# A change to a kernel

A Trainium2 kernel in Tile. Each change is traced through the code before it is run; then its result is given, and at the end why.

## The inputs

From the reference program:

~~~python
kernel_name = 'mk_recurrent_d2_jaxref_r8_9585d6'
~~~

The reference program's inputs, by name, type and shape:

~~~text
L0_attn_x: float32 [4, 512, 128]
L0_attn_Wq: float32 [128, 1024]
L0_attn_Wk: float32 [128, 1024]
L0_attn_Wv: float32 [128, 1024]
L0_attn_Wo: float32 [1024, 128]
L0_attn_betas: float32 [1, 16, 1, 64]
L0_attn_memory0: float32 [1, 16, 64, 64]
L0_attn_z0: float32 [1, 16, 1, 64]
L0_ffn_Wr: float32 [128, 8]
L0_ffn_Wg: float32 [8, 128, 64]
L0_ffn_Wu: float32 [8, 128, 64]
L0_ffn_Wd: float32 [8, 64, 128]
L0_ffn_Sg: float32 [128, 128]
L0_ffn_Su: float32 [128, 128]
L0_ffn_Sd: float32 [128, 128]
L0_ffn_expert_bias: float32 [8]
L1_attn_Wq: float32 [128, 128]
L1_attn_bq: float32 [128]
L1_attn_Wk: float32 [128, 128]
L1_attn_bk: float32 [128]
L1_attn_Wv: float32 [128, 128]
L1_attn_bv: float32 [128]
L1_attn_Wo: float32 [128, 128]
L1_attn_bo: float32 [128]
L1_attn_phase_modulators: float32 [16, 16]
L1_attn_interference_weights: float32 [16]
L1_ffn_wg1: float32 [128, 32]
L1_ffn_bg1: float32 [32]
L1_ffn_wg2: float32 [32, 8]
L1_ffn_w_in: float32 [8, 128, 256]
L1_ffn_w_out: float32 [8, 256, 128]
~~~

## The kernel

This version passes the check below. Parts that the changes do not touch are left out, as marked.

~~~python
import math
from contextlib import ExitStack
import numpy as np
import concourse.bass as bass
import concourse.tile as tile
from concourse import bass_isa, mybir
from concourse.masks import make_identity
from concourse._compat import with_exitstack
F32 = mybir.dt.float32
I32 = mybir.dt.int32
BF16 = mybir.dt.bfloat16
U32 = mybir.dt.uint32
# ... lines 13 to 15 left out
PSUM = bass.MemoryType.PSUM
P = 128
B, S, D = 4, 512, 128
NT = 16
EPS = 1e-5
H0, DK, LSEG = 16, 64, 64
NEG = -1e30
SUM_MIN, SUM_MAX = 1e-25, 1e30
CUT = 600.0
NE, F0 = 8, 64
HF, G1 = 256, 32
H1, D1, WL = 16, 8, 16
WC = 8
KERR = 2.7e-18 * 1000000.0
SCALE1 = 1.0 / math.sqrt(D1)
COS_IS_ONE = 2.0**-13
A = 0.325
# ... lines 33 to 40 left out
def channel_weights():
    s = LIMIT * np.cos((np.arange(161) + 0.5) * np.pi / 161)
    a = (1 - np.cos((np.arange(81) + 0.5) * np.pi / 81)) / 2
    parts = [np.exp(f * A * s) for f in (1, 2, 3)] + [s * s, s, np.ones_like(s)]
    c = np.linalg.lstsq(np.stack(parts, 1), np.exp(np.outer(s, a)), rcond=1e-15)[0]
    return np.polynomial.chebyshev.chebfit(2 * a - 1, c.T, POLY).T
def bc(ap, axis, n):
    shape = list(ap.shape)
    return ap.unsqueeze(axis).to_broadcast(shape[:axis] + [n] + shape[axis:])
class Kernel:
# ... lines 51 to 55 left out
    def load_first(self, pool, pool_attn):
# ... lines 57 to 60 left out
        self.wr = pool.tile([P, NE], F32, name="wr")
        nc.gpsimd.dma_start(out=self.wr, in_=i["L0_ffn_Wr"])
        self.ebias = pool.tile([P, NE], F32, name="ebias")
        nc.gpsimd.dma_start(out=self.ebias, in_=i["L0_ffn_expert_bias"].partition_broadcast(P))
        self.sg = pool.tile([P, 128], F32, name="sg")
        nc.gpsimd.dma_start(out=self.sg, in_=i["L0_ffn_Sg"])
        self.su = pool.tile([P, 128], F32, name="su")
        nc.gpsimd.dma_start(out=self.su, in_=i["L0_ffn_Su"])
        self.sd = pool.tile([P, D], F32, name="sd")
        nc.gpsimd.dma_start(out=self.sd, in_=i["L0_ffn_Sd"])
        self.wg = pool.tile([P, NE, F0], F32, name="wg")
        nc.sync.dma_start(out=self.wg, in_=i["L0_ffn_Wg"].rearrange("e d f -> d e f"))
        self.wu = pool.tile([P, NE, F0], F32, name="wu")
        nc.sync.dma_start(out=self.wu, in_=i["L0_ffn_Wu"].rearrange("e d f -> d e f"))
        self.wd = pool.tile([P, NE // 2, D], F32, name="wd")
# ... lines 76 to 89 left out
        be = i["L0_attn_betas"][0, :, 0].rearrange("(hp a p) v -> a p hp v", a=2, p=2)
# ... lines 91 to 97 left out
    def load_memory(self, pool):
# ... lines 99 to 106 left out
        for p in range(2):
            half = slice(p * 64, p * 64 + 64)
# ... lines 109 to 113 left out
        for a in range(2):
            half = self.cap[a * 64 : a * 64 + 64, a, :]
            nc.gpsimd.memset(half, CUT)
            nc.gpsimd.affine_select(
                out=half, in_=half, pattern=[[1, LSEG]], compare_op=ALU.is_ge, fill=NEG,
                base=0, channel_multiplier=-1,
            )
    def load_memory_any(self, pool):
# ... lines 122 to 125 left out
        for p in range(2):
            half = slice(p * 64, p * 64 + 64)
# ... lines 128 to 132 left out
        for p in range(2):
            half = self.mask[p * 64 : p * 64 + 64, :]
            nc.gpsimd.affine_select(
                out=half, in_=half, pattern=[[-1, LSEG]], compare_op=ALU.is_ge,
                fill=NEG, base=0, channel_multiplier=1,
            )
    def load_second_any(self, pool, keep):
        nc, i = self.nc, self.i
        for w in ("q", "k"):
# ... lines 142 to 149 left out
            for h in range(4):
                nc.gpsimd.dma_start(out=bt[h * 32 : h * 32 + D1, :], in_=bsrc[h])
            self.w1[w], self.b1[w] = t, bt
        self.wv = pool.tile([P, D], F32, name="l1wv")
        nc.sync.dma_start(out=self.wv, in_=i["L1_attn_Wv"])
        self.bv = pool.tile([P, D], F32, name="l1bv")
        nc.gpsimd.dma_start(out=self.bv, in_=i["L1_attn_bv"].partition_broadcast(P))
        self.w1["o"] = keep.tile([P, D], F32, name="l1wo")
        nc.sync.dma_start(out=self.w1["o"], in_=i["L1_attn_Wo"])
    def load_second(self, pool):
        nc, i = self.nc, self.i
        self.w1, self.b1, self.wt, self.bt = {}, {}, {}, {}
        for w in ("q", "k", "v"):
            self.w1[w] = pool.tile([P, D], F32, name=f"l1w{w}")
            nc.sync.dma_start(out=self.w1[w], in_=i[f"L1_attn_W{w}"])
            flat = pool.tile([P, D], F32, name=f"l1b{w}f")
            nc.gpsimd.dma_start(out=flat, in_=i[f"L1_attn_b{w}"].partition_broadcast(P))
            self.wt[w] = pool.tile([P, D], F32, name=f"l1w{w}t")
            self.bt[w] = pool.tile([P, D], F32, name=f"l1b{w}t")
            for to, src in ((self.wt[w], self.w1[w]), (self.bt[w], flat)):
                nc.gpsimd.tensor_copy(
                    to.rearrange("p (m r d) -> p m r d", m=4, r=4),
                    src.rearrange("p (r m d) -> p m r d", m=4, r=4),
                )
            if w != "v":
                self.b1[w] = pool.tile([P, 1], F32, name=f"l1b{w}")
                nc.gpsimd.dma_start(out=self.b1[w], in_=i[f"L1_attn_b{w}"].unsqueeze(1))
        self.b1["o"] = pool.tile([P, D], F32, name="l1bo")
        nc.gpsimd.dma_start(out=self.b1["o"], in_=i["L1_attn_bo"].partition_broadcast(P))
        self.pm = pool.tile([P, WL, H1], F32, name="pm")
        nc.gpsimd.dma_start(
            out=self.pm, in_=i["L1_attn_phase_modulators"].partition_broadcast(P)
        )
        self.iw = pool.tile([P, WL], F32, name="iw")
        nc.gpsimd.dma_start(
            out=self.iw, in_=i["L1_attn_interference_weights"].partition_broadcast(P)
        )
        self.pm_hw = pool.tile([P, 2], F32, name="pm_hw")
        self.iw_hw = pool.tile([P, 1], F32, name="iw_hw")
        phases = i["L1_attn_phase_modulators"].rearrange("w (q m o) -> o q w m", o=2, q=4)
        self.wo_rep = pool.tile([P, 4, D], F32, name="wo_rep")
        nc.gpsimd.memset(self.wo_rep, 0.0)
        wo = i["L1_attn_Wo"].rearrange("(q u d) f -> q d u f", u=4, q=4)
        for q in range(4):
            for o in range(2):
                rows = slice(o * 64 + q * WL, o * 64 + (q + 1) * WL)
                nc.gpsimd.dma_start(out=self.pm_hw[rows], in_=phases[o, q])
                nc.gpsimd.dma_start(
                    out=self.iw_hw[rows], in_=i["L1_attn_interference_weights"].unsqueeze(1)
                )
            for j in range(3):
                at = q * 32 + j * 9
                nc.sync.dma_start(out=self.wo_rep[at : at + D1], in_=wo[q])
    def load_experts(self, pool):
        nc, i = self.nc, self.i
        self.wg1 = pool.tile([P, G1], F32, name="wg1")
        nc.gpsimd.dma_start(out=self.wg1, in_=i["L1_ffn_wg1"])
        self.bg1 = pool.tile([G1, 1], F32, name="bg1")
        nc.gpsimd.dma_start(out=self.bg1, in_=i["L1_ffn_bg1"].unsqueeze(1))
        self.wg2 = pool.tile([G1, NE], F32, name="wg2")
        nc.gpsimd.dma_start(out=self.wg2, in_=i["L1_ffn_wg2"])
        self.w_in = pool.tile([P, NE, HF], F32, name="w_in")
        nc.sync.dma_start(out=self.w_in, in_=i["L1_ffn_w_in"].rearrange("e d h -> d e h"))
        self.w_out = pool.tile([P, NE, 2, D], F32, name="w_out")
        nc.sync.dma_start(
# ... lines 215 to 242 stand in the diff
        top = pool.tile([P, NT, 8], F32, name=f"top{layer}")
        idx = pool.tile([P, NT, 8], U32, name=f"idx{layer}")
        for n in range(NT):
            nc.vector.max(top[:, n, :], vals[:, n, :])
            nc.vector.max_index(idx[:, n, :], top[:, n, :], vals[:, n, :])
        idf = pool.tile([P, NT, 2], F32, name=f"idf{layer}")
        nc.vector.tensor_copy(idf, idx[:, :, 0:2])
        at = []
        for k in range(2):
            m = pool.tile([P, NT, NE], F32, name=f"at{layer}_{k}")
            nc.vector.tensor_tensor(
                m, bc(self.iota, 1, NT), bc(idf[:, :, k], 2, NE), ALU.is_equal
            )
            at.append(m)
        return top, at
    def pin(self, ins):
        return self.tc.keep_in_program_order(ins)
    def mm1(self, *args, **kw):
        return self.pin(self.nc.tensor.matmul(*args, **kw))
    def act1(self, *args, **kw):
# ... lines 263 to 335 stand in the diff
        self.sums0 = self.late.tile([P, 2, 2, 4], F32, name="sums0")
        nc.vector.memset(self.sums0, 1.0)
        with tc.tile_pool(name="a0", bufs=2) as pool, tc.tile_pool(
            name="a0p", bufs=1, space=PSUM
        ) as psum:
            nc.scalar.activation(self.gate, self.gate, AF.Sigmoid)
            gate2 = pool.tile([P, 4, 2, DK], F32, name="gate2", bufs=1)
            nc.vector.tensor_scalar(gate2, self.gate, -1.0, 1.0, ALU.mult, ALU.add)
            vone = []
            for k in range(3):
                t = pool.tile([P, 4, 2, DK + 1], F32, name=f"vone{k}", bufs=1)
                nc.gpsimd.memset(t[:, :, :, DK : DK + 1], 1.0)
                vone.append(t)
            qkv, attT, seg = {}, {}, {}
            def wide(name):
                return psum.tile([P, 2, S], F32, name=name, tag="w", bufs=3)
            def narrow(name):
                return psum.tile([P, S], F32, name=name, tag="t", bufs=2)
            def project(h):
                if h >= 2 * B:
                    return []
                qkv[h] = dst = [
                    pool.tile([P, 32, 64], F32, name=f"pj{h}_{wi}", tag=f"pj{wi}")
                    for wi in range(3)
                ]
                def chunk(wi, cq):
                    ps = narrow(f"pp{h}_{wi}_{cq}").rearrange("p (c k) -> p c k", c=4)
                    for c4 in range(4):
                        c = cq * 4 + c4
                        for p in range(2):
                            self.mm1(
                                ps[halves[p], c4, :],
                                lhsT=self.wqkv[wi][:, c * 64 : c * 64 + 64],
                                rhs=xnT[:, h * 2 + p, :], start=True, stop=True,
                            )
                    view = dst[wi].rearrange("d k (t c) -> d (k t) c", c=16)
                    self.act1(
                        view[:, :, cq * 4 : cq * 4 + 4], ps.rearrange("d c k -> d k c"), AF.Copy
# ... lines 374 to 380 left out
            def scores(n):
                q, k = blocks(n, 0), blocks(n, 1)
                ps = wide(f"sc{n}").rearrange("p x (hp c) -> p x hp c", hp=4)
                for hp in range(4):
                    for p in range(2):
                        two = slice(2 * hp, 2 * hp + 2)
                        self.mm1(
# ... lines 388 to 392 left out
                self.vec1(nc.vector.tensor_tensor(
                    e.rearrange("p x hp c -> p (x hp) c"),
                    ps.rearrange("p x hp c -> p (x hp) c"),
                    bc(self.cap.rearrange("p a j -> p (a j)"), 1, 8), ALU.min,
                ))
                self.act1(e, e, AF.Exp, scale=1.0 / math.sqrt(DK))
# ... lines 399 to 439 left out
            def memory(n):
                mz, sq = self.mz[(n % 8 + 1) % 2 + 1 if n % 8 else 0], seg[n][0]
                ps = wide(f"mm{n}")
                for hp in range(4):
                    for a in range(2):
                        at = hp % 2 * 130
# ... lines 446 to 454 left out
            def update(n):
# ... lines 456 to 465 left out
                for p in range(2):
                    half = halves[p]
# ... lines 468 to 472 left out
                for p in range(2):
                    half = halves[p]
# ... lines 475 to 479 left out
            def attend(n):
                e, v = seg[n]["e"], vone[n % 3]
                ps = wide(f"dot{n}")
                for hp in range(4):
                    for p in range(2):
                        at = (hp % 2 * 2 + p) * (DK + 1)
# ... lines 486 to 489 left out
                sums = pool.tile([P, 2, 4], F32, name=f"rd{n}", tag="rd")
# ... lines 491 to 510 left out
            def output(h):
# ... lines 512 to 520 left out
                sg = pool.tile([P, 2, D], F32, name=f"sg{h}", tag="sg")
# ... lines 522 to 569 left out
    def ffn1(self, xnT, between=()):
        nc, tc = self.nc, self.tc
        between = list(between)
        g1 = self.top.tile([P, NT, D], F32, name="g1", tag="g")
        with tc.tile_pool(name="f1", bufs=1) as pool, tc.tile_pool(
            name="f1p", bufs=1, space=PSUM
        ) as psum:
            lp = psum.tile([P, NT, NE], F32, name="lp1", tag="lp")
            for b in range(B):
                pg = psum.tile([P, 4, P], F32, name=f"pgr{b}", tag="ph", bufs=3)
# ... lines 580 to 598 left out
            top, at = self.top_two(pool, pb, 1)
# ... lines 600 to 602 left out
            nc.vector.tensor_add(gw, gw, at[1])
            acc = pool.tile([P, NT, D], F32, name="acc1")
            done = None
            for b in range(B):
                toks = xnT[:, b * 4 : b * 4 + 4, :]
                for e in range(NE):
# ... lines 609 to 611 left out
                    h = pool.tile([P, 2, 4, P], F32, name=f"h1_{b}_{e}", tag="h", bufs=3)
                    for c in range(2):
                        ph = psum.tile([P, 4, P], F32, name=f"ph{b}_{e}_{c}", tag="ph", bufs=3)
                        nc.tensor.matmul(
                            ph, lhsT=self.w_in[:, e, c * P : (c + 1) * P], rhs=toks,
# ... lines 617 to 619 left out
                    eo = psum.tile([P, 4, D], F32, name=f"eo1_{b}_{e}", tag="eo", bufs=3)
                    for k in range(4):
                        for c in range(2):
                            nc.tensor.matmul(
                                eo[:, k, :], lhsT=h[:, c, k, :], rhs=self.w_out[:, e, c, :],
                                start=(c == 0), stop=(c == 1),
                            )
                    for k in range(4):
                        n = b * 4 + k
                        if e == 0:
                            nc.vector.tensor_scalar_mul(
                                acc[:, n, :], eo[:, k, :], gw[:, n, e : e + 1]
                            )
                        else:
                            nc.vector.scalar_tensor_tensor(
                                acc[:, n, :], eo[:, k, :], gw[:, n, e : e + 1], acc[:, n, :],
                                ALU.mult, ALU.add,
                            )
            for b in range(B):
                nc.scalar.activation(
                    g1[:, b * 4 : b * 4 + 4, :], acc[:, b * 4 : b * 4 + 4, :], AF.Silu
                )
        return g1
    def cos_turns(self, out, turns, tmp):
        nc = self.nc
        nc.vector.tensor_scalar(tmp, turns, 0.25, MAGIC, ALU.add, ALU.add)
        nc.vector.scalar_tensor_tensor(tmp, tmp, MAGIC, turns, ALU.subtract, ALU.subtract)
        nc.scalar.activation(out, tmp, AF.Sin, bias=self.half_pi[: out.shape[0]], scale=-TWO_PI)
    def scales1(self, pool, keep):
        nc = self.nc
        nc.vector.tensor_scalar_mul(self.pm, self.pm, 1.0 / (2.0 * math.pi))
        tmp = pool.tile([P, WL, H1], F32, name="pmt")
        self.cos_turns(self.pm, self.pm, tmp)
        self.scl = keep.tile([P, H1, WL], F32, name="scl")
        nc.vector.scalar_tensor_tensor(
            self.scl.rearrange("p h w -> p w h"), self.pm, SCALE1, self.pm, ALU.mult, ALU.mult
        )
        nc.vector.tensor_scalar_mul(self.iw, self.iw, 1.0 / WL)
    def chebyshev(self, pool, a2, name):
        nc = self.nc
        rows, n = a2.shape
        t = pool.tile([rows, POLY + 1, n], F32, name=f"t{name}")
        nc.vector.memset(t[:, 0], 1.0)
        nc.vector.tensor_scalar_add(t[:, 1], a2, -1.0)
        for k in range(2, POLY + 1):
            nc.vector.scalar_tensor_tensor(
                t[:, k], t[:, 1], 2.0, t[:, k - 1], ALU.mult, ALU.mult
# ... lines 667 to 673 stand in the diff
        self.to_mix = keep.tile([P, 2, 2, 4, 32], F32, name="to_mix")
        nc.gpsimd.memset(self.to_mix, 0.0)
        self.diag = keep.tile([P, 4, 4], F32, name="diag")
        r = pool.tile([P, 1], F32, name="r")
        for q in range(4):
# ... lines 679 to 709 stand in the diff
            for k in range(POLY + 1):
                nc.gpsimd.memset(cw[:, j, k : k + 1], float(w[j, k]))
        a2 = pool.tile([P, H1 * WL], F32, name="a2")
        nc.vector.tensor_scalar_mul(a2, self.scl.rearrange("p h w -> p (h w)"), 2.0 / SCALE1)
        t = self.chebyshev(pool, a2, "hw")
        for x in range(2):
            own = pool.tile([P, POLY + 1], F32, name=f"own{x}")
            for j in range(3):
                sel = pool.tile([P, 1], F32, name=f"sel{x}_{j}")
                nc.vector.tensor_scalar(sel, r, 9.0 * j + 8.0, None, ALU.is_equal)
                if j == 0:
                    nc.vector.tensor_scalar_mul(own, cw[:, 3 * x], sel)
                else:
                    nc.vector.scalar_tensor_tensor(
                        own, cw[:, 3 * x + j], sel, own, ALU.mult, ALU.add
                    )
            acc = pool.tile([P, H1 * WL], F32, name=f"acc_{x}")
            nc.vector.tensor_scalar_mul(acc, t[:, 0], own[:, 0:1])
            for k in range(1, POLY + 1):
                nc.vector.scalar_tensor_tensor(
                    acc, t[:, k], own[:, k : k + 1], acc, ALU.mult, ALU.add
                )
            nc.vector.tensor_tensor(
                self.to_den[:, x], acc.rearrange("p (q u w) -> p u q w", u=4, q=4),
                bc(bc(of[32], 1, 4), 3, WL), ALU.mult,
# ... lines 735 to 740 left out
        nc.vector.scalar_tensor_tensor(b2, turns, 2.0, turns, ALU.mult, ALU.mult)
        t = self.chebyshev(pool, b2, "u")
        c = pool.tile([P, 6, 2], F32, name="c6")
        part = pool.tile([P, 6, 2], F32, name="c6p")
        for k in range(POLY + 1):
            nc.vector.tensor_tensor(
                part if k else c, bc(cw[:, :, k], 2, 2), bc(t[:, k], 1, 6), ALU.mult
            )
            if k:
                nc.vector.tensor_add(c, c, part)
        nc.vector.tensor_scalar(c, c, self.iw_hw, 1.0 / WL, ALU.mult, ALU.mult)
        for x in range(2):
            for j in range(3):
                ch = pool.tile([P, 2, 4], F32, name=f"ch{x}_{j}")
                nc.vector.tensor_tensor(
                    ch, bc(c[:, 3 * x + j], 2, 4), bc(of[WL], 1, 2), ALU.mult
                )
                nc.vector.tensor_copy(
                    self.to_mix[:, x, :, :, 9 * j : 9 * j + D1], bc(ch, 3, D1)
                )
    def begin1(self):
        nc, keep = self.nc, self.keep1
        self.bounds = keep.tile([P, 2 * B * H1 + 2], F32, name="bounds")
        self.feat = keep.tile([P, 16, ROWS1 + P], F32, name="feat")
        nc.gpsimd.memset(self.feat[:, :, ROWS1 - 1 : ROWS1], 1.0)
        self.sets1 = []
        for k in range(2):
            strip = keep.tile([P, 4, H1, STRIP], F32, name=f"strip{k}")
            nc.gpsimd.memset(strip, 0.0)
            nc.gpsimd.memset(strip[:, :, :, 26:27], 1.0)
            lin = keep.tile([P, 2, 4, 4, 32], F32, name=f"lin{k}")
            nc.gpsimd.memset(lin, 0.0)
            self.sets1.append((strip, lin))
# ... lines 774 to 777 left out
    def prepare1(self, b, xnT):
        nc, pool, psum = self.nc, self.a1q, self.a1qp
        toks = xnT[:, b * 4 : b * 4 + 4, :]
        strip, lin = self.sets1[b % 2]
        norms = self.bounds[:, 0 : 2 * B * H1].rearrange("p (a b h) -> p a b h", a=2, b=B)
        now = self.now1[b] = {"strip": strip, "lin": lin}
        def tokens(w):
# ... lines 785 to 792 left out
            def rest(ps):
# ... lines 794 to 820 left out
                for d in range(1, 5):
                    at = ROWS1 + 32 * (d - 1)
# ... lines 823 to 838 left out
        def project(w):
# ... lines 840 to 843 left out
            def rest(ps):
# ... lines 845 to 852 left out
                dram = now["parts" + w] = self.a1d.tile(
                    [H1, 2, 4, D1, S], BF16, name=f"{w}d{b}", tag=f"{w}d"
                )
                for k in range(3):
                    part = pool.tile([P, S], BF16, name=f"part{w}{b}_{k}", tag=f"part{k}")
                    nc.gpsimd.tensor_copy(part, t)
                    if k < 2:
                        left = pool.tile([P, S], F32, name=f"left{w}{b}_{k}", tag="left", bufs=2)
# ... lines 861 to 893 left out
    def operands1(self, b, m):
        nc, now = self.nc, self.now1[b]
# ... lines 896 to 901 left out
    def features1(self, b, m):
# ... lines 903 to 909 left out
        for d in range(1, 5):
            rows = slice(d * 32 - 32, d * 32)
# ... lines 912 to 915 left out
        now, psum = self.now1[b], self.a1p
# ... lines 917 to 930 left out
        psum = self.a1p
# ... lines 932 to 948 left out
        psum = self.a1p
# ... lines 950 to 971 left out
        nc, psum = self.nc, self.a1p
# ... lines 973 to 992 left out
        with tc.tile_pool(name="a1", bufs=2) as self.a1, tc.tile_pool(
            name="a1p", bufs=1, space=PSUM
        ) as self.a1p:
# ... lines 996 to 1027 left out
                    self.acc = psum.tile([P, S], F32, name=f"acc{b}_{m}", tag="acc")
# ... lines 1029 to 1118 left out
        with tc.tile_pool(name="a0c", bufs=2) as pool, tc.tile_pool(
            name="a0cp", bufs=2, space=PSUM
        ) as psum:
# ... lines 1122 to 1148 left out
                        sg = pool.tile([P, D], F32, name=f"sg{n}", tag="sg")
# ... lines 1150 to 1182 left out
        sc = psum.tile([P, 8, 64], F32, name=f"sc{name}", tag="sd")
# ... lines 1184 to 1255 left out
        dot = psum.tile([P, 4, 2, DK], F32, name=f"dot{name}", tag="sd")
# ... lines 1257 to 1274 left out
    def project1_any(self, xnT, keep):
        nc, tc = self.nc, self.tc
        self.qk = {}
        with tc.tile_pool(name="p1", bufs=1) as pool, tc.tile_pool(
            name="p1p", bufs=1, space=PSUM
        ) as psum:
            for w in ("q", "k"):
                t = keep.tile([P, 4, NT, P], F32, name=f"l1{w}T")
                for u in range(4):
                    for b in range(B):
# ... lines 1285 to 1289 left out
                        nc.scalar.activation(
                            t[:, u, b * 4 : b * 4 + 4, :], ps, AF.Identity,
                            bias=self.b1[w][:, u : u + 1],
# ... lines 1293 to 1305 left out
    def attn1_any(self, g1):
        nc, tc = self.nc, self.tc
        tag = "c"
        with tc.tile_pool(name=f"a1{tag}", bufs=2) as pool, tc.tile_pool(
# ... lines 1310 to 1328 left out
    def head1(self, pool, psum, name, n, b, h, comb):
        nc = self.nc
        u, rows = h // 4, slice((h % 4) * 32, (h % 4) * 32 + D1)
        ps = psum.tile([P, S], F32, name=f"s{name}", tag="s")
        nc.tensor.matmul(
            ps, lhsT=self.qk["q"][rows, u, n, :],
            rhs=self.qk["k"][rows, u, b * 4 : b * 4 + 4, :], start=True, stop=True,
        )
        acc = pool.tile([P, S], F32, name=f"acc{name}", tag="acc")
        for w0 in range(0, WL, WC):
            part = f"{name}_{w0}"
            ex = pool.tile([P, WC, S], F32, name=f"ex{part}", tag="ex", bufs=3)
            den = pool.tile([P, WC], F32, name=f"den{part}", tag="den")
            scl = self.scl[:, h, w0 : w0 + WC]
            nc.vector.tensor_tensor(ex, bc(ps, 1, WC), bc(scl, 2, S), ALU.mult)
            tu = pool.tile([P, WC, S], F32, name=f"tu{part}", tag="tu", bufs=1)
            tm = pool.tile([P, WC, S], F32, name=f"tm{part}", tag="tm", bufs=1)
            nc.scalar.activation(
                tu, ex, AF.Square, scale=math.sqrt(KERR / (2.0 * math.pi))
            )
            self.cos_turns(tu, tu, tm)
            nc.vector.tensor_mul(ex, ex, tu)
            nmx = pool.tile([P, WC], F32, name=f"nmx{part}", tag="nmxc")
            nc.vector.tensor_reduce(nmx, ex, AX.X, ALU.max, negate=True)
            for w in range(WC):
                nc.scalar.activation(
                    ex[:, w, :], ex[:, w, :], AF.Exp, bias=nmx[:, w : w + 1],
                    accum_out=den[:, w : w + 1],
                )
            nc.vector.reciprocal(den, den)
            nc.vector.tensor_mul(den, den, self.iw[:, w0 : w0 + WC])
            for w in range(WC):
                if w0 + w == 0:
                    nc.vector.tensor_scalar_mul(acc, ex[:, w, :], den[:, w : w + 1])
                else:
                    nc.vector.scalar_tensor_tensor(
                        acc, ex[:, w, :], den[:, w : w + 1], acc, ALU.mult, ALU.add
                    )
        pt = psum.tile([P, 4, P], F32, name=f"pt{name}", tag="pt")
        for k in range(4):
            nc.tensor.transpose(pt[:, k, :], acc[:, k * P : (k + 1) * P], self.ident)
        aT = pool.tile([P, 4, P], F32, name=f"aT{name}", tag="aT")
        nc.scalar.copy(aT, pt)
        pav = psum.tile([P, D1], F32, name=f"pav{name}", tag="o")
        for k in range(4):
            nc.tensor.matmul(
                pav, lhsT=aT[:, k, :],
                rhs=self.v[:, b * 4 + k, h * D1 : (h + 1) * D1],
                start=(k == 0), stop=(k == 3),
            )
        nc.vector.tensor_copy(comb[:, h * D1 : (h + 1) * D1], pav)
    def run(self):
        nc, tc, ctx = self.nc, self.tc, self.ctx
        self.top = ctx.enter_context(tc.tile_pool(name="top", bufs=1))
        self.eps = self.top.tile([P, 1], F32, name="eps")
        nc.vector.memset(self.eps, EPS)
        self.half_pi = self.top.tile([P, 1], F32, name="half_pi")
        nc.vector.memset(self.half_pi, math.pi / 2.0)
        self.ident = self.top.tile([P, P], F32, name="ident")
        make_identity(nc, self.ident)
        self.iota = self.top.tile([P, NE], F32, name="iota")
        nc.gpsimd.iota(
            self.iota, pattern=[[1, NE]], base=0, channel_multiplier=0,
            allow_small_or_imprecise_dtypes=True,
        )
        self.x = self.top.tile([P, NT, D], F32, name="x")
        late = self.late = ctx.enter_context(tc.tile_pool(name="late", bufs=1))
        with tc.tile_pool(name="wf1", bufs=1) as wf1:
# ... lines 1397 to 1413 stand in the diff
            ) as psum:
                xnT = self.layernorm(pool, psum, 1)
            second = ExitStack()
            keep, prep, prepp, dram = (
                tc.tile_pool(name="a1k", bufs=1, side="right"),
                tc.tile_pool(name="a1q", bufs=1, side="right"),
                tc.tile_pool(name="a1qp", bufs=1, space=PSUM, side="right"),
                tc.tile_pool(name="a1d", bufs=2, space=bass.MemoryType.DRAM),
            )
            self.keep1, self.a1q, self.a1qp, self.a1d = map(
                second.enter_context, (keep, prep, prepp, dram)
            )
            self.begin1()
            first = [
# ... lines 1428 to 1434 stand in the diff
        with tc.If(over > 0):
            self.run_any()
    def run_any(self):
        tc = self.tc
        with tc.tile_pool(name="wf1c", bufs=1) as wf1:
            self.load_experts(wf1)
# ... lines 1441 to 1451 stand in the diff
            ) as psum:
                xnT = self.layernorm(pool, psum, 3)
            g1 = self.ffn1(xnT)
        with tc.tile_pool(name="keep", bufs=1) as keep:
            with tc.tile_pool(name="l2c", bufs=1) as pool:
                self.load_second_any(pool, keep)
                self.project1_any(xnT, keep)
            self.attn1_any(g1)
@with_exitstack
def kernel_body(ctx: ExitStack, tc: tile.TileContext, ins: dict, out: bass.AP):
    Kernel(ctx, tc, ins, out).run()
_OUTS = [((4, 512, 128), "float32")]
def kernel(**inputs):
    import numpy as _np
    import concourse.bacc as _bacc
    from concourse.bass_utils import run_bass_kernel_spmd as _run
    nc = _bacc.Bacc("TRN2", target_bir_lowering=False, num_devices=1)
    arrays, args = {}, {}
    for name in inputs:
        a = _np.ascontiguousarray(inputs[name])
        arrays[f"in_{name}_dram"] = a
        args[name] = nc.dram_tensor(
# ... lines 1474 to 1479 left out
    with tile.TileContext(nc) as tc:
        kernel_body(tc, args, out)
    r = _run(nc, [arrays], core_ids=[0])
    return r.results[0]["out_0_dram"]
~~~

## The check

Each version is built for the chip and then run in the instruction-level simulator with its race detector on. The run must end, and the outputs must be finite and agree with the reference within bounds. A version can fail by a data race, a semaphore race, a deadlock, NaN or inf, wrong values, a read of memory that it has not written, or a refusal by the build. The simulator fills memory that was never written with NaN and refuses most reads of bytes that still belong to an earlier tile. Tile gives a tile its slot at its first write; tiles of one tag take their slots in the order in which the code first writes them, while other ready work may be reordered; a deadlock over slots is found when the kernel is built.

## Change 1, to the kernel above

~~~diff
--- before.py
+++ after.py
@@ -215,28 +215,35 @@
             out=self.w_out,
             in_=i["L1_ffn_w_out"].rearrange("e (c p) d -> p e c d", p=P),
         )
+    def norm_sums(self, pool, mv, layer, tiles):
+        nc = self.nc
+        for n in tiles:
+            st = pool.tile([P, 6], F32, name=f"st{layer}_{n}", tag="st", bufs=3)
+            self.vec1(nc.vector.bn_stats(st, self.x[:, n, :]))
+            self.vec1(nc.vector.bn_aggr(mv[:, n, :], st))
+    def norm_scale(self, mv, rstd, tiles):
+        self.act1(rstd[:, tiles], mv[:, tiles, 1], AF.Sqrt, bias=self.eps)
+        self.vec1(self.nc.vector.reciprocal(rstd[:, tiles], rstd[:, tiles]))
+    def normed(self, pool, mv, rstd, layer, n):
+        xn = pool.tile([P, D], F32, name=f"xn{layer}_{n}", tag="xn", bufs=4)
+        self.vec1(self.nc.vector.tensor_scalar(
+            xn, self.x[:, n, :], mv[:, n, 0:1], rstd[:, n : n + 1], ALU.subtract, ALU.mult
+        ))
+        return xn
     def layernorm(self, pool, psum, layer):
         nc = self.nc
         mv = pool.tile([P, NT, 2], F32, name=f"mv{layer}")
-        for n in range(NT):
-            st = pool.tile([P, 6], F32, name=f"st{layer}_{n}", tag="st", bufs=3)
-            nc.vector.bn_stats(st, self.x[:, n, :])
-            nc.vector.bn_aggr(mv[:, n, :], st)
         rstd = pool.tile([P, NT], F32, name=f"rstd{layer}")
-        nc.scalar.activation(rstd, mv[:, :, 1], AF.Sqrt, bias=self.eps)
-        nc.vector.reciprocal(rstd, rstd)
+        self.norm_sums(pool, mv, layer, range(NT))
+        self.norm_scale(mv, rstd, slice(0, NT))
         xnT = self.top.tile([P, NT, P], F32, name=f"xnT{layer}", tag="xnT")
         for b in range(B):
             pt = psum.tile([P, 4, P], F32, name=f"lnt{layer}_{b}", tag="t", bufs=2)
             for k in range(4):
-                n = b * 4 + k
-                xn = pool.tile([P, D], F32, name=f"xn{layer}_{n}", tag="xn", bufs=4)
-                nc.vector.tensor_scalar(
-                    xn, self.x[:, n, :], mv[:, n, 0:1], rstd[:, n : n + 1],
-                    ALU.subtract, ALU.mult,
-                )
-                nc.tensor.transpose(pt[:, k, :], xn, self.ident)
-            nc.scalar.copy(xnT[:, b * 4 : b * 4 + 4, :], pt)
+                self.pin(nc.tensor.transpose(
+                    pt[:, k, :], self.normed(pool, mv, rstd, layer, b * 4 + k), self.ident
+                ))
+            self.act1(xnT[:, b * 4 : b * 4 + 4, :], pt, AF.Copy)
         return xnT
     def top_two(self, pool, vals, layer):
         nc = self.nc
@@ -263,73 +270,181 @@
         return self.pin(self.nc.scalar.activation(*args, **kw))
     def vec1(self, ins):
         return self.pin(ins)
-    def ffn0(self, xnT):
+    def begin0(self, pool):
+        nc = self.nc
+        pick = pool.tile([96, NE // 2, 2, F0], F32, name="pick0")
+        nc.gpsimd.memset(pick, 1.0)
+        for at in range(0, 96, 32):
+            for sign in (1, -1):
+                part = pick[at : at + 32]
+                nc.gpsimd.affine_select(
+                    out=part, in_=part, pattern=[[-2 * sign, NE // 2], [-sign, 2], [0, F0]],
+                    compare_op=ALU.is_ge, fill=0.0, base=0, channel_multiplier=sign,
+                )
+        self.pick0 = pool.tile([96, NE // 2, 2, F0], BF16, name="pick0b")
+        nc.gpsimd.tensor_copy(self.pick0, pick)
+        self.parts0 = []
+        for k in range(2):
+            t = pool.tile([P, 4, 96], F32, name=f"parts{k}")
+            nc.gpsimd.memset(t, 0.0)
+            self.parts0.append(t)
+    def norm_ffn0(self, layer):
         nc, tc = self.nc, self.tc
-        g0 = self.top.tile([P, NT, D], F32, name="g0", tag="g")
-        with tc.tile_pool(name="f0", bufs=1) as pool, tc.tile_pool(
-            name="f0p", bufs=1, space=PSUM
+        v = nc.vector
+        xnT = self.top.tile([P, NT, P], F32, name=f"xnT{layer}", tag="xnT")
+        g0 = self.top.tile([P, NT, D], F32, name=f"g0_{layer}", tag="g")
+        with tc.tile_pool(name=f"f0_{layer}", bufs=1) as pool, tc.tile_pool(
+            name=f"f0p_{layer}", bufs=1, space=PSUM
         ) as psum:
-            lp = psum.tile([P, NT, NE], F32, name="lp0", tag="sh")
-            for n in range(NT):
-                nc.tensor.matmul(
-                    lp[:, n, :], lhsT=xnT[:, n, :], rhs=self.wr, start=True, stop=True
-                )
-            lg = pool.tile([P, NT, NE], F32, name="lg0")
-            nc.vector.tensor_tensor(lg, lp, bc(self.ebias, 1, NT), ALU.add)
-            top, at = self.top_two(pool, lg, 0)
-            ex = pool.tile([P, NT], F32, name="ex")
-            nc.vector.tensor_tensor(ex, top[:, :, 1], top[:, :, 0], ALU.subtract)
-            nc.scalar.activation(ex, ex, AF.Exp)
-            p1 = pool.tile([P, NT], F32, name="p1")
-            nc.vector.tensor_scalar_add(p1, ex, 1.0)
-            nc.vector.reciprocal(p1, p1)
-            p2 = pool.tile([P, NT], F32, name="p2")
-            nc.vector.tensor_mul(p2, ex, p1)
-            rw = pool.tile([P, NT, NE], F32, name="rw")
-            nc.vector.tensor_mul(rw, at[0], bc(p1, 2, NE))
-            nc.vector.tensor_mul(at[1], at[1], bc(p2, 2, NE))
-            nc.vector.tensor_add(rw, rw, at[1])
+            self.begin0(pool)
+            mv = pool.tile([P, NT, 2], F32, name=f"mv{layer}")
+            rstd = pool.tile([P, NT], F32, name=f"rstd{layer}")
+            top = pool.tile([P, NT, 8], F32, name=f"top{layer}")
+            idx = pool.tile([P, NT, 8], U32, name=f"idx{layer}")
+            now, xn, lg, rw, part, hs, eo = {}, {}, {}, {}, {}, {}, {}
+            def tiles(b):
+                return slice(b * 4, b * 4 + 4)
+            def name(what, *at):
+                return "_".join(map(str, (what, layer) + at))
+            def sums(b):
+                self.norm_sums(pool, mv, layer, range(b * 4, b * 4 + 4))
+            def normed(b):
+                xn[b] = [self.normed(pool, mv, rstd, layer, b * 4 + k) for k in range(4)]
+            def turned(b):
+                pt = psum.tile([P, 4, P], F32, name=name("lnt", b), tag="t")
+                for k in range(4):
+                    self.pin(nc.tensor.transpose(pt[:, k, :], xn[b][k], self.ident))
+                self.act1(xnT[:, tiles(b), :], pt, AF.Copy)
+            def logits(b):
+                ps = psum.tile([P, 4, NE], F32, name=name("lp", b), tag="t")
+                for k in range(4):
+                    self.mm1(
+                        ps[:, k, :], lhsT=xnT[:, b * 4 + k, :], rhs=self.wr, start=True, stop=True
+                    )
+                lg[b] = ps
+            def glu(w_gate, w_up, b, j):
+                toks = xnT[:, tiles(b), :]
+                pg = psum.tile([P, 4, P], F32, name=name("pg", b, j), tag="pg", bufs=2)
+                pu = psum.tile([P, 4, P], F32, name=name("pu", b, j), tag="pu", bufs=2)
+                self.mm1(pg, lhsT=w_gate, rhs=toks, start=True, stop=True)
+                self.mm1(pu, lhsT=w_up, rhs=toks, start=True, stop=True)
+                return pg, pu
+            def shared(b):
+                hs[b] = glu(self.sg, self.su, b, "s")
+            def shared_h(b):
+                pg, pu = hs[b]
+                h = pool.tile([P, 4, P], F32, name=name("hs", b), tag="hs", bufs=2)
+                self.act1(h, pg, AF.Silu)
+                self.vec1(v.tensor_mul(h, h, pu))
+                hs[b] = h
+            def chosen(b):
+                t = pool.tile([P, 4, NE], F32, name=name("lg", b), tag="lg", bufs=2)
+                self.vec1(v.tensor_tensor(t, lg[b], bc(self.ebias, 1, 4), ALU.add))
+                for k in range(4):
+                    n = b * 4 + k
+                    self.vec1(v.max(top[:, n, :], t[:, k, :]))
+                    self.vec1(v.max_index(idx[:, n, :], top[:, n, :], t[:, k, :]))
+                th = pool.tile([P, 4], F32, name=name("th", b), tag="th", bufs=2)
+                self.vec1(v.tensor_tensor(
+                    th, top[:, tiles(b), 1], top[:, tiles(b), 0], ALU.subtract
+                ))
+                self.act1(th, th, AF.Tanh, scale=0.5)
+                idf = pool.tile([P, 4, 2], F32, name=name("idf", b), tag="idf", bufs=2)
+                self.vec1(v.tensor_copy(idf, idx[:, tiles(b), 0:2]))
+                at = []
+                for k in range(2):
+                    m = pool.tile([P, 4, NE], F32, name=name("at", b, k), tag=f"at{k}", bufs=2)
+                    self.vec1(v.tensor_tensor(
+                        m, bc(self.iota, 1, 4), bc(idf[:, :, k], 2, NE), ALU.is_equal
+                    ))
+                    at.append(m)
+                rw[b] = th, at
+            def weights(b):
+                th, at = rw[b]
+                for k in range(2):
+                    w = pool.tile([P, 4], F32, name=name("w", b, k), tag=f"w{k}", bufs=2)
+                    self.vec1(v.tensor_scalar(w, th, k - 0.5, 0.5, ALU.mult, ALU.add))
+                    self.vec1(v.tensor_mul(at[k], at[k], bc(w, 2, NE)))
+                left, parts = at[0], self.parts0[b % 2]
+                self.vec1(v.tensor_add(left, at[0], at[1]))
+                for k in range(3):
+                    place = parts[:, :, k * 32 : k * 32 + NE]
+                    r = pool.tile([P, 4, NE], BF16, name=name("r", b, k), tag="r", bufs=2)
+                    self.vec1(v.tensor_copy(r, left))
+                    self.vec1(v.tensor_copy(place, r))
+                    if k < 2:
+                        self.vec1(v.tensor_sub(left, left, place))
+            def spread(b):
+                pt = psum.tile([P, 4, P], F32, name=name("rwt", b), tag="t")
+                for k in range(4):
+                    self.pin(nc.tensor.transpose(pt[:96, k, :], self.parts0[b % 2][:, k], self.ident))
+                part[b] = pool.tile([96, 4, P], BF16, name=name("part", b), tag="part", bufs=2)
+                self.act1(part[b], pt[:96], AF.Copy)
+            def down(b, j, h, w):
+                if j < 0:
+                    eo[b] = psum.tile([P, 4, D], F32, name=name("eo", b), tag="eo", bufs=2)
+                for k in range(4):
+                    self.mm1(
+                        eo[b][:, k, :], lhsT=h[:, k, :], rhs=w,
+                        start=(j < 0 and k == 0), stop=(j == NE // 2 - 1 and k == 3),
+                    )
+                if j == NE // 2 - 1:
+                    self.act1(g0[:, tiles(b), :], eo[b], AF.Silu)
+            first = {(b, 0): [(spread, b)] for b in range(1, B)}
+            then = {
+                (0, 0): [(turned, 1)],
+                (0, 1): [(logits, 1), (shared, 1), (sums, 2)],
+                (0, 2): [(shared_h, 1), (chosen, 1)],
+                (0, 3): [(weights, 1), (sums, 3)],
+                (1, 0): [(self.norm_scale, mv, rstd, slice(8, 16)), (normed, 2)],
+                (1, 1): [(turned, 2), (normed, 3)],
+                (1, 2): [(logits, 2), (shared, 2), (chosen, 2)],
+                (1, 3): [(shared_h, 2), (weights, 2), (turned, 3)],
+                (2, 0): [(logits, 3), (shared, 3)],
+                (2, 1): [(shared_h, 3), (chosen, 3)],
+                (2, 2): [(weights, 3)],
+            }
+            def do(list_):
+                for f, *args in list_:
+                    f(*args)
+            for b in range(2):
+                sums(b)
+                self.norm_scale(mv, rstd, tiles(b))
+                normed(b)
+                if b == 0:
+                    turned(0)
+                    logits(0)
+                    shared(0)
+            shared_h(0)
+            chosen(0)
+            weights(0)
+            spread(0)
+            late = None
             for b in range(B):
-                toks = xnT[:, b * 4 : b * 4 + 4, :]
-                def glu(w_gate, w_up, name):
-                    pg = psum.tile([P, 4, P], F32, name=f"pg{name}", tag="pg", bufs=2)
-                    pu = psum.tile([P, 4, P], F32, name=f"pu{name}", tag="pu", bufs=2)
-                    nc.tensor.matmul(pg, lhsT=w_gate, rhs=toks, start=True, stop=True)
-                    nc.tensor.matmul(pu, lhsT=w_up, rhs=toks, start=True, stop=True)
-                    h = pool.tile([P, 4, P], F32, name=f"h{name}", tag="h", bufs=3)
-                    nc.scalar.activation(h, pg, AF.Silu)
-                    nc.vector.tensor_mul(h, h, pu)
-                    return h
-                acc = pool.tile([P, 4, D], F32, name=f"acc0_{b}", tag="acc", bufs=2)
-                h = glu(self.sg, self.su, f"s{b}")
-                sh = psum.tile([P, 4, D], F32, name=f"sh{b}", tag="sh")
-                for k in range(4):
-                    nc.tensor.matmul(
-                        sh[:, k, :], lhsT=h[:, k, :], rhs=self.sd, start=True, stop=True
-                    )
-                nc.scalar.copy(acc, sh)
                 for j in range(NE // 2):
-                    h = glu(
-                        self.wg[:, 2 * j : 2 * j + 2, :].rearrange("d e f -> d (e f)"),
-                        self.wu[:, 2 * j : 2 * j + 2, :].rearrange("d e f -> d (e f)"),
-                        f"{b}_{j}",
-                    )
-                    for r in range(2):
-                        e, half = 2 * j + r, slice(r * 64, r * 64 + 64)
-                        eo = psum.tile([P, 4, D], F32, name=f"eo{b}_{e}", tag=f"eo{r}")
-                        for k in range(4):
-                            nc.tensor.matmul(
-                                eo[:, k, :], lhsT=h[half, k, :], rhs=self.wd[half, j, :],
-                                start=True, stop=True,
-                            )
-                        for k in range(4):
-                            n = b * 4 + k
-                            nc.vector.scalar_tensor_tensor(
-                                acc[:, k, :], eo[:, k, :], rw[:, n, e : e + 1], acc[:, k, :],
-                                ALU.mult, ALU.add,
-                            )
-                nc.scalar.activation(g0[:, b * 4 : b * 4 + 4, :], acc, AF.Silu)
-        return g0
+                    pair = slice(2 * j, 2 * j + 2)
+                    pg, pu = glu(
+                        self.wg[:, pair, :].rearrange("d e f -> d (e f)"),
+                        self.wu[:, pair, :].rearrange("d e f -> d (e f)"), b, j,
+                    )
+                    h = pool.tile([P, 4, P], F32, name=name("h", b, j), tag="h", bufs=3)
+                    self.act1(h, pg, AF.Silu)
+                    do(first.get((b, j), []))
+                    if late:
+                        down(*late)
+                    if j == 0:
+                        down(b, -1, hs[b], self.sd)
+                    pw = psum.tile([P, 4, P], F32, name=name("pw", b, j), tag="pw")
+                    self.mm1(
+                        pw, lhsT=self.pick0[:, j].rearrange("e r f -> e (r f)"), rhs=part[b],
+                        start=True, stop=True,
+                    )
+                    self.vec1(v.tensor_mul(h, h, pu))
+                    self.vec1(v.tensor_mul(h, h, pw))
+                    late = b, j, h, self.wd[:, j, :]
+                    do(then.get((b, j), []))
+            down(*late)
+        return xnT, g0
     def attn0(self, xnT, g0):
         nc, tc = self.nc, self.tc
         halves = [slice(0, 64), slice(64, 128)]
@@ -667,7 +782,35 @@
             )
             nc.vector.tensor_sub(t[:, k], t[:, k], t[:, k - 2])
         return t
-    def mixing1(self, pool, keep):
+    def heads1(self, pool, keep):
+        nc = self.nc
+        of = {}
+        for each in (32, WL, D1):
+            m = pool.tile([P, 4], F32, name=f"of{each}")
+            nc.gpsimd.memset(m, 1.0)
+            for at in range(0, P, each * 4):
+                part = m[at : at + each * 4]
+                nc.gpsimd.affine_select(
+                    out=part, in_=part, pattern=[[-each, 4]], compare_op=ALU.is_ge, fill=0.0,
+                    base=0, channel_multiplier=1,
+                )
+                nc.gpsimd.affine_select(
+                    out=part, in_=part, pattern=[[each, 4]], compare_op=ALU.is_ge, fill=0.0,
+                    base=each - 1, channel_multiplier=-1,
+                )
+            of[each] = m
+        self.count = keep.tile([P, 4, 4], F32, name="count")
+        nc.gpsimd.memset(self.count, 0.0)
+        nc.gpsimd.memset(self.count[64:65, 2], 1.0)
+        nc.vector.tensor_scalar_mul(self.count[0:32, 1], of[D1][0:32], SCALE1)
+        nc.vector.tensor_scalar_mul(self.count[32:64, 0], of[D1][32:64], SCALE1**2)
+        for at in range(0, P, 32):
+            rows = slice(at, at + 32)
+            nc.vector.tensor_scalar_mul(
+                self.count[rows, 3], of[D1][rows], SCALE1**2 * (1.0 if at == 96 else 2.0)
+            )
+        return of
+    def mixing1(self, pool, keep, of):
         nc = self.nc
         w = channel_weights()
         self.to_den = keep.tile([P, 2, 4, 4, WL], F32, name="to_den")
@@ -679,31 +822,6 @@
             nc.gpsimd.iota(
                 r[q * 32 : q * 32 + 32], pattern=[[0, 1]], base=0, channel_multiplier=1,
                 allow_small_or_imprecise_dtypes=True,
-            )
-        of = {}
-        for each in (32, WL, D1):
-            m = pool.tile([P, 4], F32, name=f"of{each}")
-            nc.gpsimd.memset(m, 1.0)
-            for at in range(0, P, each * 4):
-                part = m[at : at + each * 4]
-                nc.gpsimd.affine_select(
-                    out=part, in_=part, pattern=[[-each, 4]], compare_op=ALU.is_ge, fill=0.0,
-                    base=0, channel_multiplier=1,
-                )
-                nc.gpsimd.affine_select(
-                    out=part, in_=part, pattern=[[each, 4]], compare_op=ALU.is_ge, fill=0.0,
-                    base=each - 1, channel_multiplier=-1,
-                )
-            of[each] = m
-        self.count = keep.tile([P, 4, 4], F32, name="count")
-        nc.gpsimd.memset(self.count, 0.0)
-        nc.gpsimd.memset(self.count[64:65, 2], 1.0)
-        nc.vector.tensor_scalar_mul(self.count[0:32, 1], of[D1][0:32], SCALE1)
-        nc.vector.tensor_scalar_mul(self.count[32:64, 0], of[D1][32:64], SCALE1**2)
-        for at in range(0, P, 32):
-            rows = slice(at, at + 32)
-            nc.vector.tensor_scalar_mul(
-                self.count[rows, 3], of[D1][rows], SCALE1**2 * (1.0 if at == 96 else 2.0)
             )
         cw = pool.tile([P, 6, POLY + 1], F32, name="cw")
         for j in range(6):
@@ -1397,17 +1515,10 @@
             with tc.tile_pool(name="w0", bufs=1) as w0:
                 with tc.tile_pool(name="wf0", bufs=1) as wf0:
                     self.load_first(wf0, w0)
+                    xnT, g0 = self.norm_ffn0(0)
                     self.load_memory(w0)
-                    self.load_second(late)
-                    self.load_experts(wf1)
-                    with tc.tile_pool(name="ln0", bufs=1) as pool, tc.tile_pool(
-                        name="ln0p", bufs=1, space=PSUM
-                    ) as psum:
-                        xnT = self.layernorm(pool, psum, 0)
-                    with tc.tile_pool(name="mx", bufs=1) as mx:
-                        self.scales1(mx, late)
-                        self.mixing1(mx, late)
-                        g0 = self.ffn0(xnT)
+                self.load_second(late)
+                self.load_experts(wf1)
                 self.attn0(xnT, g0)
             with tc.tile_pool(name="ln1", bufs=1) as pool, tc.tile_pool(
                 name="ln1p", bufs=1, space=PSUM
@@ -1428,7 +1539,11 @@
                 (lambda pe=pe, rest=rest: (lambda ps: lambda: rest(ps))(pe()))
                 for pe, rest in self.prepare1(0, xnT).values()
             ]
-            g1 = self.ffn1(xnT, first)
+            with tc.tile_pool(name="mx", bufs=1) as mx:
+                of = self.heads1(mx, late)
+                g1 = self.ffn1(xnT, first)
+                self.scales1(mx, late)
+                self.mixing1(mx, late, of)
         flag = self.attn1(xnT, g1)
         second.close()
         over = nc.values_load(flag[0:1, 0:1], min_val=0, max_val=1)
@@ -1441,11 +1556,7 @@
             with tc.tile_pool(name="w0c", bufs=1) as w0:
                 self.load_first(w0, w0)
                 self.load_memory_any(w0)
-                with tc.tile_pool(name="ln2", bufs=1) as pool, tc.tile_pool(
-                    name="ln2p", bufs=1, space=PSUM
-                ) as psum:
-                    xnT = self.layernorm(pool, psum, 2)
-                g0 = self.ffn0(xnT)
+                xnT, g0 = self.norm_ffn0(2)
                 self.attn0_any(xnT, g0)
             with tc.tile_pool(name="ln3", bufs=1) as pool, tc.tile_pool(
                 name="ln3p", bufs=1, space=PSUM
~~~

### Trace

1. Hunks in order.
 - `layernorm` splits into `norm_sums`, `norm_scale`, `normed`. Tags `st` (3), `xn` (4), `t` are unchanged, and the operations become pinned.
 - `ffn0` becomes `begin0` and `norm_ffn0`. PSUM tags are `t` 1, `pg` 2, `pu` 2, `eo` 2, `pw` 1. New SBUF tiles include `pick0`, `parts0`, `part` and `hs`.
 - `mixing1` loses `of` and `count` to `heads1`.
 - `run` moves `load_memory`, `load_second`, `load_experts`, `scales1`, `mixing1`, and keeps `mx` open around `ffn1`.
 - `run_any` calls `norm_ffn0(2)`.

2. PSUM space: every tile holds at most 4×128×4 = 2048 bytes, one bank. 1+2+2+2+1 = 8 banks, exactly the eight that the Trainium skill's PSUM page gives. `a1qp` is entered later and closed before `run_any`. The sum fits.

3. Can the single `t` slot lock under pinned order?
 - Prologue: `turned(0)` ends with its `act1`. `logits(0)` holds the slot until `chosen(0)` reads `lg[0]`, and `spread(0)` comes after that.
 - Block 0: `turned(1)` at (0,0), `logits(1)` at (0,1), `chosen(1)` at (0,2).
 - Block 1: `spread(1)` at (1,0), `turned(2)` at (1,1), `logits(2)` then `chosen(2)` at (1,2), `turned(3)` at (1,3).
 - Block 2: `spread(2)` at (2,0), `logits(3)` after it, `chosen(3)` at (2,1). `spread(3)` follows at (3,0).
 Each holder's last reader is written before the next holder's first write, so no cycle forms.

4. `pg` and `pu`, two slots X and Y:
 - shared 0 X, (0,0) Y, (0,1) X after `shared_h(0)`, shared 1 Y, (0,2) X, (0,3) X again after (0,2)'s readers.
 - (1,0) Y after `shared_h(1)`, (1,1) X, (1,2) Y, shared 2 X, (1,3) Y, (2,0) Y again after (1,3)'s readers.
 - shared 3 takes X and is freed by `shared_h(3)` at (2,1), where that step's glu uses Y.
 The wait always points backward in the code.

5. SBUF tags: `normed(1)` needs the four `xn` slots that `turned(0)` frees, and `normed(3)` stands after `turned(2)` in the (1,1) list. `hs`: `hs[0]` is read at (0,0), and `hs[2]` is written at (1,3). `h` has three slots and only the previous trip is late. `part[b]` is last read at (b,3), and two buffers cover the next. All orders agree.

6. Does `eo` accumulate correctly with one `start`? `start=(j < 0 and k == 0)` clears the bits of the whole bank on all 128 partitions. For k = 1, 2, 3 at j = -1 the bits are clear, so those columns are overwritten. At j = 0..3 they add. The Trainium skill's PSUM page states this rule and that matmuls start and complete in program order; `mm1` pins them. At (1,0) `down(*late)` finishes eo[0] with j = 3 and its Silu, and only then does `down(1,-1)` open eo[1] in the other bank. No group is cleared midway.

7. Expert weights: with d = top1 − top0, th = tanh(d/2). k = 0 gives 0.5 − 0.5th = 1/(1+e^d); k = 1 gives 0.5 + 0.5th. Both equal the old p1 and p2. Three bf16 parts are taken by successive subtraction, so the remainder after the third is near fp32 rounding; the product is not a plain bf16 weight.

8. Selection: over each 32-row block, sign +1 keeps p − 2j − r ≥ 0 and sign −1 keeps the reverse, leaving p = 2j + r. This needs p counted from the slice's start, as `heads1` also assumes for `m[at : at + each * 4]` with base 0. Rows 0, 32, 64 plus expert then sum the three parts. `parts0` columns 8..31 of each block are zero from `memset`, so the transposes read no unwritten bytes. Output rows 96..127 of `pt` are never read, since `pt[:96]` is copied.

9. Operands: `pw` is [96,128] bf16 by [96,512] bf16 into fp32, one bank. The parts are transposed in F32 with an F32 identity. Each vector operation takes one PSUM input (`lg[b]`, `pu`, `pw`). GpSimd touches only SBUF. `wd[:, j, :]` contracts both 64-row halves; the old reads `wd[half, j, :]` show that both are loaded, and h is already weighted per half. Nothing illegal appears.

10. `parts0[b % 2]`: `weights(2)` at (1,3) rewrites set 0 after `spread(0)`; `weights(3)` at (2,2) rewrites set 1 after `spread(1)` at (1,0). `spread(2)` and `spread(3)` follow their own writes.

11. Normalisation: `sums(2)` at (0,1) and `sums(3)` at (0,3) precede `norm_scale` over slice(8,16) at (1,0), and blocks 0 and 1 have their own scale in the prologue. All 16 tiles of `mv` and `rstd` are written before use.

12. Moved blocks: could a removed `scales1` or `mixing1` leave an early reader? `scl`, `to_den`, `to_mix` and `diag` are now made after `ffn1`. `attn0` ran after them before, and `prepare1`'s closures run inside `ffn1`. `count` is created by `heads1` ahead of `ffn1`. The bodies of `prepare1` and the end of `begin1` are left out; no printed line there reads the later names. `of` lives in `mx`, which stays open through `mixing1`. `load_second` still precedes `scales1`.

13. Space: `mx` now stands beside `f1`, `a1k` and `a1q` rather than `f0`, `wf0`, `w0`. `POLY`, `ROWS1` and `STRIP` are not printed, so no total can be formed; some risk stays open.

14. `run_any` now pins instructions inside `tc.If`, in `norm_ffn0(2)` and `layernorm` 3. The order asked for follows code order, so it contradicts no block boundary in the printed lines.

15. No printed line yields a fault. The riskiest new access is the four-column `eo` accumulation with a single `start`, closed by `start=(j < 0 and k == 0)` under pinned order. What remains is the unprinted space total and the unprinted readers of the moved tiles. The forecast is a pass.

Verdict before the run: it passes the check (chance of passing: 77 in 100).

### Result

The version passed the check.

## Why change 1 passed

A near version deadlocked:

~~~text
DeadlockException: Deadlock detected!
Tile pw_0_0_2_326 (needed by I-327, InstMatmult from kernel.py::268) is waiting for a slot of tag 'pw' of pool 'f0p_0' (bufs=1); all of that tag's slots are held by lp_0_1_295.
If the tiles on a line above must be live at the same time, raise bufs= for their tag or give some of them another tag.
  line 1587, in kernel: with tile.TileContext(nc) as tc:
~~~

From that version to this one (the hunks that bear on the fault; 3 others are left out):

~~~diff
--- before.py
+++ after.py
@@ -317,5 +317,5 @@
                 self.act1(xnT[:, tiles(b), :], pt, AF.Copy)
             def logits(b):
-                ps = psum.tile([P, 4, NE], F32, name=name("lp", b), tag="pw")
+                ps = psum.tile([P, 4, NE], F32, name=name("lp", b), tag="t")
                 for k in range(4):
                     self.mm1(
~~~

The easiest place to break was the lifetime of the `lp` tile under pinned order. `logits(1)` runs at the end of trip (0,1). Its only reader, the `ALU.add` in `chosen(1)`, comes in the list after trip (0,2). Between them, trip (0,2) writes a new `pw` tile and reads it with `v.tensor_mul(h, h, pw)`.

In the near version `lp` had `tag="pw"`, which has one slot. `lp_0_1_295` held it when `pw_0_0_2_326` needed it for its matmul. The reader that would free the slot is pinned by `vec1` behind the multiply that reads that same `pw` tile, so neither could go first. The message names the two tiles, the tag and `bufs=1`; the pinned order is read from the code. The build found this, so no program existed.

Here `ps = psum.tile([P, 4, NE], F32, name=name("lp", b), tag="t")` puts `lp` in the single slot used by `turned` and `spread`. From `logits(1)` to `chosen(1)` no other `t` tile is written; the next is `spread(1)` at (1,0). `logits(2)` and `chosen(2)` share one list with only `shared(2)` between them, and `logits(3)` at (2,0) is read at (2,1) before `spread(3)` at (3,0). Each `pw` tile now meets only earlier `pw` tiles, each read in its own trip.

On a chip. No chip run of this version is shown, and a pass in the simulator leaves that open.

The trace in hindsight. The forecast was right. Step 3 decided it: it walks every holder of the single `t` slot in order and shows each one read before the next is written. It did not set out the same walk for `pw`, whose one slot is the place where the near version locked; the code closes that, since each `pw` tile is read by `v.tensor_mul(h, h, pw)` in its own trip. Steps 12 and 13 rested partly on left-out lines (`prepare1`, `POLY`, `ROWS1`, `STRIP`). The pass settles for the check that the pools fit, that no moved tile is read too early, and that the row counting assumed in step 8 gives right values.

To carry over. When a software-pipelined kernel with pinned instruction order lets tiles share a one-slot PSUM tag, list every tile of that tag in code order and check that each one's last reader comes before the next one's first write or, where it comes later, is not pinned behind a reader of that next tile or otherwise made to wait for that write.
